# A change to a kernel

A Trainium2 kernel in raw Bass. Each change is traced through the code before it is run; then its result is given, and at the end why.

## The inputs

From the reference program:

~~~python
kernel_name = 'mk_sandwich_d1_jaxref_r4_61a4e9'
~~~

The reference program's inputs, by name, type and shape:

~~~text
L0_attn_x: float32 [8, 512, 256]
L0_attn_W_in: float32 [256, 1024]
L0_attn_b_in: float32 [1024]
L0_attn_conv_w: float32 [512, 1, 4]
L0_attn_conv_b: float32 [512]
L0_attn_W_bc: float32 [512, 1024]
L0_attn_b_bc: float32 [1024]
L0_attn_log_decay: float32 [512]
L0_attn_W_out: float32 [512, 256]
L0_attn_b_out: float32 [256]
L0_ffn_attention_mask: float32 [4, 1, 1024, 1024]
L0_ffn_position_ids: int32 [4, 1024]
L0_ffn_router_w: float32 [256, 1]
L0_ffn_router_b: float32 [1]
L0_ffn_wq: float32 [256, 256]
L0_ffn_wk: float32 [256, 256]
L0_ffn_wv: float32 [256, 256]
L0_ffn_wo: float32 [256, 256]
L0_ffn_w1: float32 [256, 1024]
L0_ffn_w2: float32 [1024, 256]
L0_ffn_ln1: float32 [256]
L0_ffn_ln2: float32 [256]
~~~

## The kernel

This version passes the check below. Parts that the changes do not touch are left out, as marked.

~~~python
from contextlib import ExitStack
import numpy as np
import concourse.bass as bass
from concourse import mybir
P = 128
NB, NT, D = 8, 512, 256
DI, TAPS = 512, 4
H, HD, F = 16, 16, 1024
NP_ROWS, S_TAB = 4, 1024
SLOTS = int(0.125 * NT)
KC = SLOTS - 1
TT = NT // P
KD, KI, KF = D // P, DI // P, F // P
PAIRS = NB // 2
# ... lines 15 to 24 left out
C_W, C_UNSEL, C_COS, C_SIN, C_MROW, C_OROW = D, D + 1, D + 2, D + 10, D + 18, D + 19
PAY = D + 20
TCW = PAY - C_COS
HALF = HD // 2
K_ID, K_TRI, K_IOTA, K_INV, K_MROW, K_OROW, K_HEAD, K_SEL = 0, 128, 640, 704, 712, 744, 776, 784
K_ALL = 785
# ... lines 31 to 53 left out
        self.sem, self.n, self.index = sem, len(events), {e: k + 1 for k, e in enumerate(events)}
    def at(self, rep, event=None):
        return rep * self.n + (self.index[event] if event is not None else self.n)
def began(rep):
    return not isinstance(rep, int) or rep >= 0
def build(nc, x, W_in, b_in, conv_w, conv_b, W_bc, b_bc, log_decay, W_out, b_out, mask, pos, router_w,
          router_b, wq, wk, wv, wo, w1, w2, ln1, ln2, consts, out):
    ctx = ExitStack()
    with ctx:
        def sb(name, shape, dt=F32):
            return ctx.enter_context(nc.sbuf_tensor(name, [P] + list(shape), dt))
        def semaphore(name):
            return ctx.enter_context(nc.semaphore(name))
        def signal(name, events):
            return Signal(semaphore(name), events)
        WinH, WinL = sb("WinH", [KD, 2 * DI], F32R), sb("WinL", [KD, 2 * DI], F32R)
        WbcH, WbcL = sb("WbcH", [KI, 2 * DI], F32R), sb("WbcL", [KI, 2 * DI], F32R)
        WoutH, WoutL = sb("WoutH", [KI, D], F32R), sb("WoutL", [KI, D], F32R)
        Wqkv, Wo = sb("Wqkv", [KD, 3 * D]), sb("Wo", [KD, D])
        W1, W2 = sb("W1", [KD, F]), sb("W2", [KF, D])
        K = sb("K", [K_ALL])
# ... lines 75 to 77 left out
        rw, bout, rb = sb("rw", [D]), sb("bout", [D]), sb("rb", [1])
        decay, hbin, vbias = sb("decay", [KI]), sb("hbin", [KI]), sb("vbias", [KI])
        tokc = sb("tokc", [NB, TT, TCW])
        X = sb("X", [2, TT, D])
        LNH, LNL = sb("LNH", [KD, NT], F32R), sb("LNL", [KD, NT], F32R)
        U = sb("U", [2, TAPS - 1 + NT])
        V = sb("V", [2, NT])
        S = sb("S", [2, NT])
        SH, SL = sb("SH", [KI, NT], F32R), sb("SL", [KI, NT], F32R)
        G = sb("G", [KI, NT])
        Y = sb("Y", [2, NT])
# ... lines 89 to 91 left out
        YH, YL = sb("YH", [KI, NT], F32R), sb("YL", [KI, NT], F32R)
        A = sb("A", [TT, D])
        HB = sb("HB", [TT, D])
        XR, junk = HB, HB[:, 0:2, :].rearrange("p i d -> p (i d)")
        pay = sb("pay", [2, TT, PAY])
        onehot = sb("onehot", [2, TT, SLOTS])
# ... lines 98 to 101 left out
        nge, tie, rank = sb("nge", [TT]), sb("tie", [TT]), sb("rank", [TT])
# ... lines 103 to 124 left out
        idx = sb("idx", [2], U32)
# ... lines 126 to 133 left out
        bank = [ctx.enter_context(nc.psum_tensor(f"bank{i}", [P, 512], F32)) for i in range(8)]
# ... lines 135 to 137 left out
        x_in, xr_in, out_stored, mask_in, scattered = (semaphore(n) for n in (
# ... lines 139 to 141 left out
        set_pool = signal("set_pool", ["wbc"])
# ... lines 143 to 145 left out
        T4, C4 = range(TT), range(KI)
# ... lines 147 to 153 left out
        u_out = signal("u_out", [f"{k}{c}" for c in C4 for k in "uv"])
        g_out = signal("g_out", [f"g{c}" for c in C4])
        conv = signal("conv", [f"{c}{j}" for c in C4 for j in range(TAPS - 1)])
        s_hi, s_lo = signal("s_hi", [f"{k}{c}" for c in C4 for k in ("", "r")]), signal("s_lo", [f"{c}" for c in C4])
        wbc = signal("wbc", [f"{k}{c}" for c in C4 for k in "bc"])
        b_out_ = signal("b_out", [f"{c}" for c in C4])
        ssm = signal("ssm", [f"{k}{c}" for c in C4 for k in ("scan", "c", "y")])
        y_hi, y_lo = signal("y_hi", [f"{c}" for c in C4]), signal("y_lo", [f"{c}" for c in C4])
        wout = signal("wout", [f"{i}" for i in T4])
        post = signal("post", [f"a{i}" for i in T4] + [f"{k}{i}" for k in ("as", "aa") for i in T4] + ["ave", "aneg"]
# ... lines 164 to 170 stand in the diff
        bpe = signal("slots_pe", ["gather", "hnT", "maskT", "qk", "v", "mask", "qkT", "s0", "s1", "at0", "at1", "pv",
                                  "oT", "wo", "hn2T", "w1a", "w1b", "w2"])
        bact = signal("slots_act", ["gs", "hnT", "hnTT0", "hnTT1", "v00", "v01", "v10", "v11", "ms", "qT", "exp", "at0", "oT", "hn2T",
                                    "ge0", "ge1"])
        bdve = signal("slots_dve", ["idx", "st", "ag", "ve", "hs", "ss", "ssve", "hn", "mt", "r1", "r2", "r3", "q1",
                                    "q2", "kb0", "kb1", "sc0", "sc1", "max", "sub", "at1", "rden", "on", "x1s",
                                    "ss2", "ss2ve", "hn2", "x2", "ws", "ho", "f", "fst", "fag", "fve", "fn", "os"])
        bpool = signal("slots_roots", ["h", "hn", "hn2", "f"])
        x_rows = x.rearrange("b (i p) d -> b p i d", p=P)
        out_rows = out.rearrange("b (i p) d -> b p i d", p=P)
# ... lines 181 to 195 stand in the diff
            for step in ROW:
                name, k = step
                if name in BEFORE:
                    if not first:
                        do(name, t - 1, 1 - q, k)
                elif name in NEXT:
                    if not last:
# ... lines 203 to 212 stand in the diff
            do("pre_n", 0, 0, 0)
            do("turn", 0, 0, 0)
# ... lines 215 to 227 stand in the diff
            return isinstance(t, int) and t == n
        @block.sync
        def _(sp):
            sp.dma_start(K[:, :], consts).then_inc(s_k, 16)
            sp.dma_start(X[:, 0], x_rows[0]).then_inc(x_in, 16)
            sp.dma_start(rawin, W_in.rearrange("(k p) n -> p k n", p=P)).then_inc(s_win, 16)
            for v, r, n in ((b_in, R_BIN, 8), (b_bc, R_BBC, 8), (conv_b, R_CB, 4), (log_decay, R_LD, 4),
                            (ln1, R_LN1, 2), (ln2, R_LN2, 2)):
                sp.dma_start(rows[r:r + n, :], v.rearrange("(r p) -> r p", p=P)).then_inc(s_vec, 16)
            sp.dma_start(posi[0:16, :], pos[:, 0:NT].rearrange("b (i p) -> b i p", p=P)).then_inc(s_vec, 16)
            sp.dma_start(convw[:, :, :], conv_w.rearrange("(c p) o j -> p c (o j)", p=P)).then_inc(s_vec, 16)
            sp.dma_start(rw[:, :], router_w.rearrange("d o -> o d").to_broadcast([P, D])).then_inc(s_vec, 16)
            sp.dma_start(bout[:, :], b_out.rearrange("(o d) -> o d", o=1).to_broadcast([P, D])).then_inc(s_vec, 16)
            sp.dma_start(rb[:, :], router_b.rearrange("(o d) -> o d", o=1).to_broadcast([P, 1])).then_inc(s_vec, 16)
            sp.dma_start(rawbc, W_bc.rearrange("(k p) n -> p k n", p=P)).then_inc(s_wbc, 16)
            sp.dma_start(rawout, W_out.rearrange("(k p) n -> p k n", p=P)).then_inc(s_wout, 16)
            sp.dma_start(X[:, 1], x_rows[1]).then_inc(x_in, 16)
            for j, w in enumerate((wq, wk, wv)):
                sp.dma_start(Wqkv[:, :, j * D:(j + 1) * D], w.rearrange("(k p) n -> p k n", p=P)).then_inc(s_wb, 16)
            sp.dma_start(Wo[:, :, :], wo.rearrange("(k p) n -> p k n", p=P)).then_inc(s_wb, 16)
            sp.dma_start(W1[:, :, :], w1.rearrange("(k p) n -> p k n", p=P)).then_inc(s_wb, 16)
            sp.dma_start(W2[:, :, :], w2.rearrange("(k p) n -> p k n", p=P)).then_inc(s_wb, 16)
            def residual(t):
                if began(t - 1):
                    sp.wait_ge(ranked.sem, ranked.at(t - 1))
                sp.dma_start(XR[:, :, :], x_rows[t]).then_inc(xr_in, 16)
            def next_x(t, q):
                if began(t - 2):
                    sp.wait_ge(turned.sem, turned.at(t - 2))
# ... lines 257 to 263 stand in the diff
            store(0)
            residual(1)
            with sp.Fori(1, PAIRS - 1) as p:
# ... lines 267 to 278 left out
            sp.wait_ge(out_stored, 16 * NB)
            sp.wait_ge(scattered, 16 * PAIRS)
        @block.tensor
        def _(pe):
            def split_product(o, wh, wl, ah, al, n_k, w_cols, a_cols, done, weights_move):
                n = 0
                for k in range(n_k):
                    for w, a in ((wh, ah), (wh, al), (wl, ah)):
                        ws, as_ = w[:, k, w_cols], a[:, k, a_cols]
                        l, r = (as_, ws) if weights_move else (ws, as_)
                        mm = pe.matmul(o, l, r, start=(n == 0), stop=(n == 3 * n_k - 1))
                        n += 1
                mm.then_inc(done, 1)
# ... lines 292 to 296 left out
            def turn(t, q, k):
                if k == 0:
# ... lines 299 to 301 left out
                    if not is_row(t, 1):
                        if began(t - 3):
                            pe.wait_ge(ranked.sem, ranked.at(t - 3, "tie3"))
                    if began(t - 1):
                        pe.wait_ge(ln_lo.sem, ln_lo.at(t - 1))
                else:
                    pe.wait_ge(ln_hi.sem, ln_hi.at(t, "k0"))
                    pe.wait_ge(ln_lo.sem, ln_lo.at(t, "k0"))
# ... lines 310 to 322 stand in the diff
                    elif j == 1 and began(t - 1):
                        pe.wait_ge(ssm.sem, ssm.at(t - 1, f"c{c + 2}"))
                elif j == 0:
                    pe.wait_ge(u_out.sem, u_out.at(t, f"v{c - 2}"))
                else:
                    pe.wait_ge(g_out.sem, g_out.at(t, f"g{c - 2}"))
# ... lines 329 to 368 stand in the diff
                if is_row(t, NB - 1) or is_row(t, NB - 2):
                    if began(t - 1):
                        pe.wait_ge(ranked.sem, ranked.at(t - 1))
                else:
                    pe.wait_ge(ln_lo.sem, ln_lo.at(t + 2))
                for i in T4:
                    pe.transpose(TURN[:, i * P:(i + 1) * P],
# ... lines 376 to 382 stand in the diff
                        mm = pe.matmul(B5[half_rows[q], 0:PAY], onehot[:, q, i, :], pay[:, q, i, :],
                                       start=(i == 0), stop=(i == TT - 1))
                mm.then_inc(bpe.sem, 1)
            def b2(r):
# ... lines 387 to 389 left out
                mm.then_inc(bpe.sem, 1)
# ... lines 391 to 393 left out
                mm.then_inc(bpe.sem, 1)
            def b3(r):
# ... lines 396 to 410 left out
            def b4(r):
# ... lines 412 to 415 left out
            def b5(r):
# ... lines 417 to 428 left out
            def b6(r):
# ... lines 430 to 435 left out
            def b7(r):
# ... lines 437 to 444 left out
                pe.wait_ge(bdve.sem, bdve.at(r, "on"))
# ... lines 446 to 448 left out
            def b9(r):
# ... lines 450 to 458 left out
            def b11(r):
                pe.wait_ge(bact.sem, bact.at(r, "hn2T"))
                for m in range(KF):
# ... lines 462 to 464 left out
                    if m % 4 == 3:
                        mm.then_inc(bpe.sem, 1)
            def b12(r):
# ... lines 468 to 470 left out
                mm.then_inc(bpe.sem, 1)
            B = [b1, b2, b3, b4, b5, b6, b7, b8, b9, b10, b11, b12]
            def do(name, t, q, k):
# ... lines 474 to 484 stand in the diff
                    B[k - 1](t)
            run_all(pe, do)
        @block.scalar
        def _(act):
            act.wait_ge(s_win, 16)
            act.copy(WinH[:, :, :], rawin).then_inc(set_act.sem, 1)
            flat = tokc[:, :, :, :].rearrange("p b i c -> p (b i) c")
            def setup_more():
                act.wait_ge(set_dve.sem, set_dve.at(0, "cols"))
                act.activation(decay[:, :], cols[:, R_LD:R_LD + KI], ACT.Exp).then_inc(set_act.sem, 1)
                act.mul(hbin[:, :], cols[:, R_BIN + KI:R_BIN + 2 * KI], 0.5).then_inc(set_act.sem, 1)
                act.wait_ge(s_wbc, 16)
                act.copy(WbcH[:, :, :], rawbc).then_inc(set_act.sem, 1)
                act.wait_ge(s_wout, 16)
                act.mul(WoutH[:, :, :], rawout, 0.5).then_inc(set_act.sem, 1)
            def trig():
                act.wait_ge(set_dve.sem, set_dve.at(0, "ang16"))
                act.activation(flat[:, :, HALF:2 * HALF], ang, ACT.Sin).then_inc(set_act.sem, 1)
                act.activation(flat[:, :, 0:HALF], red, ACT.Sin).then_inc(set_act.sem, 1)
# ... lines 504 to 510 left out
            def post_n(t):
                act.wait_ge(roots_post.sem, roots_post.at(t, "ma"))
                scale_tiles(1, lambda i: A[:, i, :], lambda i: A[:, i, :], scaled)
            def post_h(t, q):
                act.wait_ge(roots_post.sem, roots_post.at(t, "mx1"))
                scale_tiles(2, lambda i: HB[:, i, :], lambda i: pay[:, q, i, 0:D], scaled)
            def post_z(t):
                act.wait_ge(roots_post.sem, roots_post.at(t, "h"))
                act.wait_ge(scaled.sem, scaled.at(t, "h3"))
                act.wait_ge(post.sem, post.at(t, "w3"))
                for i in T4:
                    act.activation(A[:, i, :], HB[:, i, :], ACT.Copy, scale=rs[:, 3, i:i + 1]).then_inc(scaled.sem, 1)
            def turn(t, k):
                act.wait_ge(turned.sem, turned.at(t, f"t{k}"))
# ... lines 525 to 531 stand in the diff
                        act.wait_ge(s_hi.sem, s_hi.at(t - 1, f"r{c + 2}"))
                else:
# ... lines 534 to 542 stand in the diff
                if c >= 2:
                    act.wait_ge(s_lo.sem, s_lo.at(t, f"{c - 2}"))
                elif began(t - 1):
                    act.wait_ge(s_lo.sem, s_lo.at(t - 1, f"{c + 2}"))
                act.activation(S[:, c % 2, :], V[:, c % 2, :], ACT.Silu).then_inc(s_hi.sem, 1)
# ... lines 548 to 569 stand in the diff
                if began(t - 1):
                    act.wait_ge(wout.sem, wout.at(t - 1))
                act.copy(YH[:, c, :], Y[:, c % 2, :]).then_inc(y_hi.sem, 1)
            def b1(r):
                act.wait_ge(bpe.sem, bpe.at(r, "gather"))
                act.copy(GS, B5[:, 0:PAY]).then_inc(bact.sem, 1)
            def b2(r):
                act.wait_ge(bpe.sem, bpe.at(r, "hnT"))
                act.copy(HT, B6[:, 0:D].rearrange("p (k n) -> p k n", k=KD)).then_inc(bact.sem, 1)
                for k in range(KD):
                    act.copy(HTT[:, k, :, :].rearrange("p q (e n) -> p q e n", e=2),
                             B6[:, k * P:(k + 1) * P].rearrange("p (q n) -> p q n", q=2).unsqueeze(2)
                             .to_broadcast([P, 2, 2, SLOTS])).then_inc(bact.sem, 1)
            def b3(r):
                act.wait_ge(bpe.sem, bpe.at(r, "v"))
# ... lines 585 to 588 left out
                act.wait_ge(bpe.sem, bpe.at(r, "mask"))
                act.copy(MS, B7[:, 0:SLOTS]).then_inc(bact.sem, 1)
            def b4(r):
                act.wait_ge(bpe.sem, bpe.at(r, "qkT"))
                act.copy(QT, B5[:, 0:D].rearrange("p (k n) -> p k n", k=KD)).then_inc(bact.sem, 1)
            def b5(r):
# ... lines 595 to 597 left out
            def b6(r):
                act.wait_ge(bpe.sem, bpe.at(r, "at0"))
                act.copy(AT[:, 0:4, :], B6[:, :].rearrange("p (h n) -> p h n", h=4)).then_inc(bact.sem, 1)
            def b7(r):
                act.wait_ge(bpe.sem, bpe.at(r, "oT"))
                act.copy(HT, B6[:, 0:D].rearrange("p (k n) -> p k n", k=KD)).then_inc(bact.sem, 1)
            def b8(r):
                act.wait_ge(bpe.sem, bpe.at(r, "hn2T"))
                act.copy(HT, B6[:, 0:D].rearrange("p (k n) -> p k n", k=KD)).then_inc(bact.sem, 1)
            def b9(r):
                for g in range(2):
                    act.wait_ge(bpe.sem, bpe.at(r, "w1a" if g == 0 else "w1b"))
                    act.activation(GE[:, 4 * g:4 * g + 4, :], bank[6 + g][:, :].rearrange("p (h n) -> p h n", h=4),
                                   ACT.Gelu_apprx_tanh).then_inc(bact.sem, 1)
            AT_STEP = {1: b1, 2: b2, 3: b3, 4: b4, 5: b5, 6: b6, 8: b7, 10: b8, 11: b9}
            def do(name, t, q, k):
                if name == "turn":
                    turn(t, k)
# ... lines 616 to 626 stand in the diff
                    pre_n(t, q)
                elif name == "post_n":
                    post_n(t)
                elif name == "post_h":
                    post_h(t, q)
# ... lines 632 to 640 stand in the diff
        @block.gpsimd
        def _(pool):
            def root(which, sig, rep, event, done, root_event, mean=True):
                pool.wait_ge(sig.sem, sig.at(rep, event))
                pool.tensor_tensor(rs[:, which, :], ve[:, which, :], half[:, :], ALU.pow).then_inc(done.sem, 1)
                if mean:
                    pool.wait_ge(done.sem, done.at(rep, root_event))
                    pool.tensor_tensor(negr[:, which, :], neg[:, which, :], rs[:, which, :], ALU.mult).then_inc(done.sem, 1)
            def setup_pool():
                pool.wait_ge(set_act.sem, set_act.at(0, "wbc"))
                pool.tensor_tensor(WbcL[:, :, :], rawbc, WbcH[:, :, :].bitcast(F32), ALU.subtract).then_inc(set_pool.sem, 1)
            def slo(t, c):
                pool.wait_ge(s_hi.sem, s_hi.at(t, f"r{c}"))
                pool.tensor_tensor(SL[:, c, :], S[:, c % 2, :], SH[:, c, :].bitcast(F32), ALU.subtract).then_inc(s_lo.sem, 1)
            def ylo(t, c):
                pool.wait_ge(y_hi.sem, y_hi.at(t, f"{c}"))
                pool.tensor_tensor(YL[:, c, :], Y[:, c % 2, :], YH[:, c, :].bitcast(F32), ALU.subtract).then_inc(y_lo.sem, 1)
# ... lines 658 to 676 stand in the diff
                pool.tensor_tensor(brs[:, :], bve[:, :], bhalf, ALU.pow).then_inc(bpool.sem, 1)
            def b1(r):
                broot(r, "ve")
# ... lines 680 to 682 left out
            def b13(r):
                broot(r, "fve")
                pool.wait_ge(bdve.sem, bdve.at(r, "os"))
                pool.wait_ge(out_stored, (r * 2 + 1) * 16 + 16)
# ... lines 687 to 693 stand in the diff
                elif name == "turn" and k == 1 and is_row(t, 0):
                    setup_pool()
                elif name == "silu":
                    slo(t, k)
                elif name == "yhi":
                    ylo(t, k)
                elif name == "post_a":
                    post_a(t, q)
                elif name == "post_n":
                    post_n(t, q)
                elif name == "post_x":
                    root(2, post, t, "xneg", roots_post, "x1")
                    root(3, post, t, "hve", roots_post, "h", mean=False)
                elif name == "post_z":
                    post_z(t, q)
                elif name == "slots":
                    if k == 1:
                        pair[0] = t + 1
                        b1(t)
                    elif k == 9:
                        broot(t, "ss2ve")
                    elif k == 13:
                        b13(t)
# ... lines 717 to 719 left out
        def _(dve):
# ... lines 721 to 728 left out
            def setup_first():
# ... lines 730 to 736 left out
                setup(dve.tensor_tensor(vbias[:, :], vbias[:, :], cols[:, R_CB:R_CB + KI], ALU.add))
            def setup_more():
                dve.wait_ge(set_act.sem, set_act.at(0, "edecay"))
                setup(dve.tensor_scalar(decay[:, :], decay[:, :], 1.0, None, ALU.add))
                setup(dve.reciprocal(decay[:, :], decay[:, :]))
                dve.wait_ge(set_act.sem, set_act.at(0, "wout"))
                setup(dve.scalar_tensor_tensor(WoutL[:, :, :].rearrange("p k n -> p (k n)"),
                                               big[:, 6144:7168], 0.5,
# ... lines 745 to 751 stand in the diff
                pb = tpos[:, :].unsqueeze(2).to_broadcast([P, NB * TT, HALF])
                fb = K[:, K_INV:K_INV + HALF].unsqueeze(1).to_broadcast([P, NB * TT, HALF])
                setup(dve.tensor_tensor(ang, pb, fb, ALU.mult))
                for shift, dst in ((0.25, red), (0.0, ang)):
                    setup(dve.tensor_scalar(trn, ang, 1.0 / TWO_PI, shift, ALU.mult, ALU.add))
                    setup(dve.tensor_scalar(trn, trn, MAGIC, None, ALU.add))
                    setup(dve.tensor_scalar(trn, trn, MAGIC, None, ALU.subtract))
                    src = ang
                    for part in (PI_A, PI_B, PI_C, PI_D):
                        setup(dve.scalar_tensor_tensor(dst, trn, -part, src, ALU.mult, ALU.add))
                        src = dst
                setup(dve.tensor_scalar(red, red, float(np.pi / 2), None, ALU.add))
                setup(dve.tensor_copy(tokc[:, :, :, C_MROW - C_COS],
# ... lines 765 to 783 stand in the diff
                for i in T4:
                    dve.bn_aggr(mv[:, which, i, :], stats[:, which, i, :]).then_inc(sig.sem, 1)
                dve.wait_ge(sig.sem, sig.at(t, f"{tag[1]}3"))
                dve.tensor_scalar(ve[:, which, :], mv[:, which, :, 1], eps, None, ALU.add).then_inc(sig.sem, 1)
                dve.tensor_scalar(neg[:, which, :], mv[:, which, :, 0], -1.0, None, ALU.mult).then_inc(sig.sem, 1)
            def pre_s(t, q):
                dve.wait_ge(x_in, t * 16 + 16)
                statistics(0, pre, t, ("st", "ag"), lambda i: X[:, q, i, :], 1e-5, "ve")
            def turn(t, k):
                dve.wait_ge(ln_hi.sem, ln_hi.at(t, f"k{k}"))
                dve.tensor_tensor(LNL[:, k, :], TURN[:, :], LNH[:, k, :].bitcast(F32), ALU.subtract).then_inc(ln_lo.sem, 1)
            def convolve(t, c):
                for j in range(TAPS - 1):
                    if j == 0:
                        dve.wait_ge(u_out.sem, u_out.at(t, f"v{c}"))
                    else:
                        dve.wait_ge(conv.sem, conv.at(t, f"{c}{j - 1}"))
                    dve.scalar_tensor_tensor(V[:, c % 2, :], U[:, c % 2, j:j + NT], convw[:, c, j:j + 1],
                                             V[:, c % 2, :], ALU.mult, ALU.add).then_inc(conv.sem, 1)
            def scan(t, c):
# ... lines 804 to 820 stand in the diff
                    dve.wait_ge(out_stored, (t - 1) * 16 + 16)
# ... lines 822 to 834 stand in the diff
                dve.tensor_tensor(ve[:, 3, :], ve[:, 3, :], rs[:, 2, :], ALU.mult).then_inc(post.sem, 1)
                dve.wait_ge(post.sem, post.at(t, "v2"))
                dve.tensor_scalar(ve[:, 3, :], ve[:, 3, :], 1e-5, None, ALU.add).then_inc(post.sem, 1)
            def post_h(t, q):
                for i in T4:
                    dve.wait_ge(scaled.sem, scaled.at(t, f"h{i}"))
                    dve.tensor_tensor_reduce(out=A[:, i, :], in0=HB[:, i, :], in1=rw[:, :], scale=1.0, scalar=0.0,
# ... lines 842 to 852 stand in the diff
                                      accum_out=nge[:, i:i + 1]).then_inc(ranked.sem, 1)
                    dve.wait_ge(ranked.sem, ranked.at(t, f"nge{i}"))
# ... lines 855 to 867 stand in the diff
            def b1(r):
                dve.wait_ge(bact.sem, bact.at(r, "gs"))
                link(dve.tensor_copy(idx[:, :], GS[:, C_MROW:C_OROW + 1]), r, "idx")
# ... lines 871 to 887 left out
            def b2(r):
                dve.wait_ge(bpe.sem, bpe.at(r, "maskT"))
                link(dve.tensor_copy(MT, B7[:, :].rearrange("p (k n) -> p k n", k=TT)), r, "mt")
            def b3(r):
# ... lines 892 to 903 left out
            def b4(r):
# ... lines 905 to 912 left out
            def b5(r):
# ... lines 914 to 924 left out
            def b6(r):
                dve.wait_ge(bpe.sem, bpe.at(r, "at1"))
                dve.tensor_copy(AT[:, 4:8, :], B7[:, :].rearrange("p (h n) -> p h n", h=4)).then_inc(bdve.sem, 1)
            def b7(r):
# ... lines 929 to 933 left out
            def b9(r):
                dve.wait_ge(bpe.sem, bpe.at(r, "wo"))
                link(dve.tensor_tensor(X1S, B5[:, 0:D], HS, ALU.add), r, "x1s")
                rms(r, X1S, "ss2", "hn2")
            def b12(r):
                dve.wait_ge(bpe.sem, bpe.at(r, "w2"))
# ... lines 940 to 942 left out
                link(dve.scalar_tensor_tensor(FS, X1S, bws[:, 0:1], FS, ALU.mult, ALU.add), r, "f")
# ... lines 944 to 947 left out
                link(dve.tensor_scalar(bve[:, :], bmv[:, 1:2], 1e-5, None, ALU.add), r, "fve")
            def b13(r):
# ... lines 950 to 956 stand in the diff
                    pre_s(t, q)
                    if is_row(t, 0):
# ... lines 959 to 981 stand in the diff
_INS = ["L0_attn_x", "L0_attn_W_in", "L0_attn_b_in", "L0_attn_conv_w", "L0_attn_conv_b", "L0_attn_W_bc",
        "L0_attn_b_bc", "L0_attn_log_decay", "L0_attn_W_out", "L0_attn_b_out", "L0_ffn_attention_mask",
# ... lines 984 to 997 left out
~~~

## The check

Each version is built for the chip and then run in the instruction-level simulator with its race detector on. The run must end, and the outputs must be finite and agree with the reference within bounds. A version can fail by a data race, a semaphore race, a deadlock, NaN or inf, wrong values, a read of memory that it has not written, or a refusal by the build. The simulator fills memory that was never written with NaN and refuses most reads of bytes that still belong to an earlier tile.

## Change 1, to the kernel above

~~~diff
--- before.py
+++ after.py
@@ -164,7 +164,7 @@
                       + [f"{k}{i}" for k in ("xs", "xg") for i in T4] + ["xve", "xneg"] + ["v1", "v2", "hve"]
                       + [f"w{i}" for i in T4] + ["wb"])
         scaled = signal("scaled", [f"{k}{i}" for k in "nhz" for i in T4])
-        x1_out = signal("x1_out", ["tokc", "x1", "out"])
+        x1_out = signal("x1_out", ["tokc"] + [f"{k}{i}" for k in ("x1", "out") for i in T4])
         wrow = signal("wrow", [f"{i}" for i in T4])
         ranked = signal("ranked", [f"{k}{i}" for i in T4 for k in ("nge", "tie")] + ["rank", "unsel"]
                         + [f"hot{i}" for i in T4])
@@ -181,15 +181,20 @@
         mask_rows = mask.rearrange("b o s (h c) -> (b o s h) c", c=NT)
         out_flat = out.rearrange("b n d -> (b n) d")
         block = ctx.enter_context(nc.Block())
+        def u_pair(c, q):
+            return (c + q) % 2
+        def out_pair(q):
+            return 1 - q
+        def b_pair(c, q):
+            return (c + 1 + q) % 2
         ROW = [("u", 0), ("g", 0), ("u", 1), ("g", 1), ("silu", 0), ("u", 2), ("g", 2), ("silu", 1), ("pre_s", 0),
                ("u", 3), ("g", 3), ("silu", 2), ("out_of", 0), ("silu", 3), ("pre_n", 0), ("post_a", 0),
-               ("b", 0), ("c", 0), ("turn", 0), ("post_n", 0), ("b", 1), ("yhi", 0), ("c", 1), ("turn", 1),
-               ("post_x", 0), ("b", 2), ("yhi", 1), ("c", 2), ("post_h", 0), ("b", 3), ("yhi", 2), ("post_z", 0),
-               ("c", 3), ("yhi", 3), ("spread", 0), ("rank", 0)]
-        GATHER_AFTER = ("rank", 0)
-        SLOT_STEPS = {("u", 1): (2,), ("g", 2): (3,), ("out_of", 0): (4,), ("b", 0): (5,),
-                      ("b", 1): (6,), ("c", 1): (7,), ("b", 2): (8,), ("c", 2): (9,), ("b", 3): (10,),
-                      ("c", 3): (11,), ("rank", 0): (12, 13)}
+               ("b", 0), ("post_n", 0), ("c", 0), ("turn", 0), ("b", 1), ("post_x", 0), ("yhi", 0), ("c", 1),
+               ("turn", 1), ("post_h", 0), ("b", 2), ("post_z", 0), ("spread", 0), ("yhi", 1), ("c", 2), ("rank", 0),
+               ("b", 3), ("yhi", 2), ("rank", 1), ("c", 3), ("yhi", 3)]
+        SLOT_STEPS = {1: {("g", 0): (1,), ("g", 2): (2,), ("out_of", 0): (3,), ("b", 0): (4,), ("b", 1): (5,),
+                          ("c", 1): (6,), ("b", 2): (7,), ("c", 2): (8,), ("b", 3): (9,), ("c", 3): (10,)},
+                      0: {("u", 1): (11,), ("g", 2): (12,), ("out_of", 0): (13,), ("c", 1): (14,)}}
         NEXT = ("pre_s", "pre_n", "turn")
         BEFORE = ("out_of", "post_a", "post_n", "post_x", "post_h", "post_z", "spread", "rank")
         def run_row(do, t, q, r=None, first=False, last=False):
@@ -203,10 +208,8 @@
                         do(name, t + 1, 1 - q, k)
                 else:
                     do(name, t, q, k)
-                if r is not None and q == 0 and step == GATHER_AFTER:
-                    do("slots", r, 0, 1)
-                if r is not None and q == 1:
-                    for n in SLOT_STEPS.get(step, ()):
+                if r is not None:
+                    for n in SLOT_STEPS[q].get(step, ()):
                         do("slots", r, 0, n)
         def run_all(eng, do):
             do("pre_s", 0, 0, 0)
@@ -215,13 +218,18 @@
             do("turn", 0, 0, 1)
             run_row(do, 0, 0, first=True)
             run_row(do, 1, 1)
+            run_row(do, 2, 0)
             with eng.Fori(1, PAIRS - 1) as p:
-                run_row(do, p * 2, 0, r=p - 1)
                 run_row(do, p * 2 + 1, 1, r=p - 1)
-            run_row(do, NB - 2, 0, r=PAIRS - 2)
+                run_row(do, p * 2 + 2, 0, r=p - 1)
             run_row(do, NB - 1, 1, r=PAIRS - 2, last=True)
-            for name in BEFORE:
-                do(name, NB - 1, 1, 0)
+            for name, k in [("out_of", 0), ("slots", 11), ("post_a", 0), ("post_n", 0), ("slots", 12), ("post_x", 0),
+                            ("post_h", 0), ("spread", 0), ("slots", 13), ("post_z", 0), ("rank", 0), ("rank", 1),
+                            ("slots", 14)]:
+                if name == "slots":
+                    do(name, PAIRS - 2, 0, k)
+                else:
+                    do(name, NB - 1, 1, k)
             for n in range(1, 14):
                 do("slots", PAIRS - 1, 0, n)
         def is_row(t, n):
@@ -257,7 +265,7 @@
                 sp.wait_ge(pre.sem, pre.at(t - 1, "st0"))
                 sp.dma_start(X[:, q], x_rows[t]).then_inc(x_in, 16)
             def store(t):
-                sp.wait_ge(x1_out.sem, x1_out.at(t, "out"))
+                sp.wait_ge(x1_out.sem, x1_out.at(t))
                 sp.dma_start(out_rows[t], A[:, :, :]).then_inc(out_stored, 16)
             residual(0)
             next_x(2, 0)
@@ -310,13 +318,13 @@
                 for i in T4:
                     mm = pe.transpose(TURN[:, i * P:(i + 1) * P], X[:, q, i, k * P:(k + 1) * P], ident)
                 mm.then_inc(turned.sem, 1)
-            def into(t, c, j):
+            def into(t, q, c, j):
                 if c == 0 and j == 0:
                     pe.wait_ge(ln_hi.sem, ln_hi.at(t))
                     pe.wait_ge(ln_lo.sem, ln_lo.at(t))
                     if is_row(t, 0):
                         pe.wait_ge(set_dve.sem, set_dve.at(0, "win"))
-                b = 2 * (c % 2) + j
+                b = 2 * u_pair(c, q) + j
                 if c < 2:
                     if j == 0 and began(t - 1):
                         pe.wait_ge(b_out_.sem, b_out_.at(t - 1, f"{c + 2}"))
@@ -329,40 +337,38 @@
                 m = 4 * j + c
                 split_product(bank[b][:, :], WinH, WinL, LNH, LNL, KD, slice(m * P, (m + 1) * P),
                               slice(0, NT), win.sem, False)
-            def out_of(t):
+            def out_of(t, q):
                 pe.wait_ge(y_lo.sem, y_lo.at(t))
+                b = 2 * out_pair(q)
                 for i in T4:
                     if i % 2 == 0:
-                        if not is_row(t, NB - 1):
-                            if i == 0:
-                                pe.wait_ge(u_out.sem, u_out.at(t + 1, "v2"))
-                            else:
-                                pe.wait_ge(g_out.sem, g_out.at(t + 1, "g2"))
+                        if is_row(t, NB - 1):
+                            pe.wait_ge(ssm.sem, ssm.at(t, "c2"))
+                        elif i == 0:
+                            pe.wait_ge(u_out.sem, u_out.at(t + 1, "v2"))
                         else:
-                            pe.wait_ge(ssm.sem, ssm.at(t, "c3"))
-                            pe.wait_ge(b_out_.sem, b_out_.at(t))
-                    split_product(bank[i // 2][:, (i % 2) * D:(i % 2 + 1) * D], WoutH, WoutL, YH, YL, KI,
+                            pe.wait_ge(g_out.sem, g_out.at(t + 1, "g2"))
+                    split_product(bank[b + i // 2][:, (i % 2) * D:(i % 2 + 1) * D], WoutH, WoutL, YH, YL, KI,
                                   slice(0, D), slice(i * P, (i + 1) * P), wout.sem, True)
-            def bc(t, c, j):
+            def bc(t, q, c, j):
                 if c == 0 and j == 0:
                     pe.wait_ge(s_hi.sem, s_hi.at(t))
                     pe.wait_ge(s_lo.sem, s_lo.at(t))
                     if is_row(t, 0):
                         pe.wait_ge(set_pool.sem, set_pool.at(0, "wbc"))
-                b = 2 * (c % 2) + j
-                if c == 0 and not is_row(t, 0):
+                if c == 0 and j == 0:
+                    pe.wait_ge(u_out.sem, u_out.at(t, "v3"))
+                elif c == 0:
+                    pe.wait_ge(g_out.sem, g_out.at(t, "g3"))
+                elif c == 1:
                     if began(t - 1):
                         pe.wait_ge(post.sem, post.at(t - 1, "a3" if j else "a1"))
-                elif c < 2 and j == 0:
-                    pe.wait_ge(u_out.sem, u_out.at(t, f"v{2 + c}"))
-                elif c < 2:
-                    pe.wait_ge(g_out.sem, g_out.at(t, f"g{2 + c}"))
                 elif j == 0:
                     pe.wait_ge(b_out_.sem, b_out_.at(t, f"{c - 2}"))
                 else:
                     pe.wait_ge(ssm.sem, ssm.at(t, f"c{c - 2}"))
                 m = 4 * j + c
-                split_product(bank[b][:, :], WbcH, WbcL, SH, SL, KI, slice(m * P, (m + 1) * P),
+                split_product(bank[2 * b_pair(c, q) + j][:, :], WbcH, WbcL, SH, SL, KI, slice(m * P, (m + 1) * P),
                               slice(0, NT), wbc.sem, False)
             def spread(t, q):
                 pe.wait_ge(post.sem, post.at(t, "wb"))
@@ -376,7 +382,7 @@
                                  pay[:, q, i, C_W:C_W + 1].to_broadcast([P, P]), ident).then_inc(wrow.sem, 1)
             half_rows = [slice(0, 64), slice(64, 128)]
             def b1(r):
-                pe.wait_ge(x1_out.sem, x1_out.at(r * 2 + 1, "x1"))
+                pe.wait_ge(x1_out.sem, x1_out.at(r * 2 + 1, "x13"))
                 pe.wait_ge(ranked.sem, ranked.at(r * 2 + 1))
                 for q in range(2):
                     for i in T4:
@@ -474,11 +480,11 @@
                 if name == "turn":
                     turn(t, q, k)
                 elif name in "ug":
-                    into(t, k, "ug".index(name))
+                    into(t, q, k, "ug".index(name))
                 elif name == "out_of":
-                    out_of(t)
+                    out_of(t, q)
                 elif name in "bc":
-                    bc(t, k, "bc".index(name))
+                    bc(t, q, k, "bc".index(name))
                 elif name == "spread":
                     spread(t, q)
                 elif name == "slots" and k <= len(B):
@@ -525,7 +531,7 @@
                 if began(t - 1):
                     act.wait_ge(win.sem, win.at(t - 1))
                 act.copy(LNH[:, k, :], TURN[:, :]).then_inc(ln_hi.sem, 1)
-            def u(t, c):
+            def u(t, q, c):
                 act.wait_ge(win.sem, win.at(t, f"u{c}"))
                 if c < 2:
                     if began(t - 1):
@@ -534,9 +540,9 @@
                     act.wait_ge(s_hi.sem, s_hi.at(t, f"r{c - 2}"))
                 if is_row(t, 0) and c == 0:
                     act.wait_ge(set_dve.sem, set_dve.at(0, "vbias"))
-                act.activation(U[:, c % 2, TAPS - 1:], bank[2 * (c % 2)][:, :], ACT.Identity,
+                act.activation(U[:, c % 2, TAPS - 1:], bank[2 * u_pair(c, q)][:, :], ACT.Identity,
                                bias=cols[:, R_BIN + c:R_BIN + c + 1]).then_inc(u_out.sem, 1)
-                act.activation(V[:, c % 2, :], bank[2 * (c % 2)][:, :], ACT.Identity, bias=vbias[:, c:c + 1],
+                act.activation(V[:, c % 2, :], bank[2 * u_pair(c, q)][:, :], ACT.Identity, bias=vbias[:, c:c + 1],
                                scale=convw[:, c, TAPS - 1:TAPS]).then_inc(u_out.sem, 1)
             def silu(t, c):
                 act.wait_ge(conv.sem, conv.at(t, f"{c}2"))
@@ -548,22 +554,22 @@
                 if began(t - 1):
                     act.wait_ge(wbc.sem, wbc.at(t - 1))
                 act.activation(SH[:, c, :], V[:, c % 2, :], ACT.Silu).then_inc(s_hi.sem, 1)
-            def gate(t, c):
+            def gate(t, q, c):
                 act.wait_ge(win.sem, win.at(t, f"g{c}"))
                 if is_row(t, 0) and c == 0:
                     act.wait_ge(set_act.sem, set_act.at(0, "hbin"))
                 if began(t - 1):
                     act.wait_ge(ssm.sem, ssm.at(t - 1, f"y{c}"))
-                act.activation(G[:, c, :], bank[2 * (c % 2) + 1][:, :], ACT.Tanh, bias=hbin[:, c:c + 1],
+                act.activation(G[:, c, :], bank[2 * u_pair(c, q) + 1][:, :], ACT.Tanh, bias=hbin[:, c:c + 1],
                                scale=0.5).then_inc(g_out.sem, 1)
-            def bout_(t, c):
+            def bout_(t, q, c):
                 act.wait_ge(wbc.sem, wbc.at(t, f"b{c}"))
                 if c >= 2:
                     act.wait_ge(y_lo.sem, y_lo.at(t, f"{c - 2}"))
                 else:
                     if began(t - 1):
                         act.wait_ge(y_lo.sem, y_lo.at(t - 1, f"{c + 2}"))
-                act.activation(Y[:, c % 2, :], bank[2 * (c % 2)][:, :], ACT.Identity,
+                act.activation(Y[:, c % 2, :], bank[2 * b_pair(c, q)][:, :], ACT.Identity,
                                bias=cols[:, R_BBC + c:R_BBC + c + 1]).then_inc(b_out_.sem, 1)
             def yhi(t, c):
                 act.wait_ge(ssm.sem, ssm.at(t, f"y{c}"))
@@ -616,11 +622,9 @@
                     if is_row(t, 0) and k == 1:
                         setup_more()
                 elif name == "u":
-                    u(t, k)
+                    u(t, q, k)
                 elif name == "g":
-                    gate(t, k)
-                    if is_row(t, 0) and k == 3:
-                        trig()
+                    gate(t, q, k)
                 elif name == "silu":
                     silu(t, k)
                 elif name == "pre_n":
@@ -632,9 +636,11 @@
                 elif name == "post_z":
                     post_z(t)
                 elif name == "b":
-                    bout_(t, k)
+                    bout_(t, q, k)
                 elif name == "yhi":
                     yhi(t, k)
+                    if is_row(t, 0) and k == 3:
+                        trig()
                 elif name == "slots" and k in AT_STEP:
                     AT_STEP[k](t)
             run_all(act, do)
@@ -658,19 +664,21 @@
             def post_a(t, q):
                 if q == 0 and not is_row(t, 0):
                     if began((t // 2 if isinstance(t, int) else pair[0]) - 1):
-                        pool.wait_ge(bpe.sem, bpe.at((t // 2 if isinstance(t, int) else pair[0]) - 1, "mask"))
+                        pool.wait_ge(bpe.sem, bpe.at((t // 2 if isinstance(t, int) else pair[0]) - 1, "gather"))
                 if is_row(t, 0):
                     pool.wait_ge(set_act.sem, set_act.at(0, "cos"))
                     pool.wait_ge(set_dve.sem, set_dve.at(0, "rows"))
                 pool.tensor_copy(pay[:, q, :, C_COS:PAY], tokc[:, t, :, :]).then_inc(x1_out.sem, 1)
                 root(1, post, t, "aneg", roots_post, "a")
             def post_n(t, q):
-                pool.wait_ge(scaled.sem, scaled.at(t, "n3"))
                 pool.wait_ge(xr_in, t * 16 + 16)
-                pool.tensor_tensor(pay[:, q, :, 0:D], A[:, :, :], XR[:, :, :], ALU.add).then_inc(x1_out.sem, 1)
+                for i in T4:
+                    pool.wait_ge(scaled.sem, scaled.at(t, f"n{i}"))
+                    pool.tensor_tensor(pay[:, q, i, 0:D], A[:, i, :], XR[:, i, :], ALU.add).then_inc(x1_out.sem, 1)
             def post_z(t, q):
-                pool.wait_ge(scaled.sem, scaled.at(t, "z3"))
-                pool.tensor_tensor(A[:, :, :], A[:, :, :], pay[:, q, :, 0:D], ALU.add).then_inc(x1_out.sem, 1)
+                for i in T4:
+                    pool.wait_ge(scaled.sem, scaled.at(t, f"z{i}"))
+                    pool.tensor_tensor(A[:, i, :], A[:, i, :], pay[:, q, i, 0:D], ALU.add).then_inc(x1_out.sem, 1)
             pair = [None]
             def broot(r, event):
                 pool.wait_ge(bdve.sem, bdve.at(r, event))
@@ -687,7 +695,6 @@
                 pool.tensor_tensor(spare[:, 1:2], bhalf, bhalf, ALU.mult)
                 pool.indirect_dma_start(out_flat, bass.IndirectOffsetOnAxis(ap=idx[:, 1:2], axis=0),
                                         OS, None).then_inc(scattered, 16)
-                pool.wait_ge(scattered, r * 16 + 16)
             def do(name, t, q, k):
                 if name == "pre_s":
                     root(0, pre, t, "neg", roots, "x")
@@ -745,7 +752,6 @@
                                                WoutH[:, :, :].rearrange("p k n -> p (k n)").bitcast(F32),
                                                ALU.mult, ALU.subtract))
             def setup_tokens():
-                dve.wait_ge(set_pool.sem, set_pool.at(0))
                 last_row = tpos[:, (NP_ROWS - 1) * TT:NP_ROWS * TT].unsqueeze(1)
                 rest = tpos[:, NP_ROWS * TT:].rearrange("p (b i) -> p b i", i=TT)
                 setup(dve.tensor_copy(rest, last_row.to_broadcast([P, NB - NP_ROWS, TT])))
@@ -765,19 +771,23 @@
                                       K[:, K_MROW:K_MROW + NB * TT].rearrange("p (b i) -> p b i", i=TT)))
                 setup(dve.tensor_copy(tokc[:, :, :, C_OROW - C_COS],
                                       K[:, K_OROW:K_OROW + NB * TT].rearrange("p (b i) -> p b i", i=TT)))
+            def setup_slots():
                 dve.wait_ge(s_wb, 16 * 6)
                 for k in range(KD):
                     setup(dve.tensor_scalar(Wqkv[:, k, :], Wqkv[:, k, :], cols[:, R_LN1 + k:R_LN1 + k + 1], None, ALU.mult))
                 for k in range(KD):
                     setup(dve.tensor_scalar(W1[:, k, :], W1[:, k, :], cols[:, R_LN2 + k:R_LN2 + k + 1], None, ALU.mult))
+                dve.wait_ge(set_pool.sem, set_pool.at(0))
                 setup(dve.memset(VB, 0.0))
                 setup(dve.memset(VB[0:64, :, :, HD:HD + 1], 1.0))
                 setup(dve.memset(VB[64:128, :, :, VW + HD:VW + HD + 1], 1.0))
                 setup(dve.memset(SC, 0.0))
             def carry():
                 dve.memset(spare[:, 0:1], 0.0)
-            def statistics(which, sig, t, tag, src, eps, name):
+            def statistics(which, sig, t, tag, src, eps, name, x1=False):
                 for i in T4:
+                    if x1:
+                        dve.wait_ge(x1_out.sem, x1_out.at(t, f"x1{i}"))
                     dve.bn_stats(stats[:, which, i, :], src(i)).then_inc(sig.sem, 1)
                 dve.wait_ge(sig.sem, sig.at(t, f"{tag[0]}3"))
                 carry()
@@ -804,17 +814,17 @@
                 dve.wait_ge(b_out_.sem, b_out_.at(t, f"{c}"))
                 dve.tensor_tensor_scan(Y[:, c % 2, :], decay[:, c:c + 1].to_broadcast([P, NT]), Y[:, c % 2, :], 0.0,
                                        ALU.mult, ALU.add).then_inc(ssm.sem, 1)
-            def c_and_gate(t, c):
+            def c_and_gate(t, q, c):
                 dve.wait_ge(wbc.sem, wbc.at(t, f"c{c}"))
                 dve.wait_ge(ssm.sem, ssm.at(t, f"scan{c}"))
-                dve.scalar_tensor_tensor(Y[:, c % 2, :], bank[2 * (c % 2) + 1][:, :],
+                dve.scalar_tensor_tensor(Y[:, c % 2, :], bank[2 * b_pair(c, q) + 1][:, :],
                                          cols[:, R_BBC + KI + c:R_BBC + KI + c + 1], Y[:, c % 2, :],
                                          ALU.add, ALU.mult).then_inc(ssm.sem, 1)
                 dve.wait_ge(g_out.sem, g_out.at(t, f"g{c}"))
                 dve.wait_ge(ssm.sem, ssm.at(t, f"c{c}"))
                 dve.scalar_tensor_tensor(Y[:, c % 2, :], G[:, c, :], 1.0, Y[:, c % 2, :],
                                          ALU.add, ALU.mult).then_inc(ssm.sem, 1)
-            def post_a(t):
+            def post_a(t, q):
                 if is_row(t, 0):
                     dve.wait_ge(set_act.sem, set_act.at(0, "cos"))
                 if began(t - 1):
@@ -822,13 +832,12 @@
                 for i in T4:
                     if i % 2 == 0:
                         dve.wait_ge(wout.sem, wout.at(t, f"{i + 1}"))
-                    dve.tensor_tensor(A[:, i, :], bank[i // 2][:, (i % 2) * D:(i % 2 + 1) * D], bout[:, :],
+                    dve.tensor_tensor(A[:, i, :], bank[2 * out_pair(q) + i // 2][:, (i % 2) * D:(i % 2 + 1) * D], bout[:, :],
                                       ALU.add).then_inc(post.sem, 1)
                 dve.wait_ge(post.sem, post.at(t, "a3"))
                 statistics(1, post, t, ("as", "aa"), lambda i: A[:, i, :], 1e-5, "ave")
             def post_x(t, q):
-                dve.wait_ge(x1_out.sem, x1_out.at(t, "x1"))
-                statistics(2, post, t, ("xs", "xg"), lambda i: pay[:, q, i, 0:D], 1e-5, "xve")
+                statistics(2, post, t, ("xs", "xg"), lambda i: pay[:, q, i, 0:D], 1e-5, "xve", x1=True)
                 dve.wait_ge(roots_post.sem, roots_post.at(t, "x1"))
                 dve.tensor_tensor(ve[:, 3, :], mv[:, 2, :, 1], rs[:, 2, :], ALU.mult).then_inc(post.sem, 1)
                 dve.wait_ge(post.sem, post.at(t, "v1"))
@@ -842,11 +851,12 @@
                                              op0=ALU.mult, op1=ALU.add, accum_out=rank[:, i:i + 1]).then_inc(post.sem, 1)
                 dve.wait_ge(post.sem, post.at(t, "w3"))
                 dve.tensor_scalar(pay[:, q, :, C_W], rank[:, :], rb[:, 0:1], None, ALU.add).then_inc(post.sem, 1)
-            def rank_(t, q):
+            def rank_(t, q, half_):
                 w = lambda i: pay[:, q, i, C_W:C_W + 1]
-                dve.wait_ge(wrow.sem, wrow.at(t))
-                dve.wait_ge(scaled.sem, scaled.at(t))
-                for i in T4:
+                if half_ == 0:
+                    dve.wait_ge(wrow.sem, wrow.at(t))
+                    dve.wait_ge(scaled.sem, scaled.at(t))
+                for i in (2 * half_, 2 * half_ + 1):
                     if i:
                         dve.wait_ge(ranked.sem, ranked.at(t, f"tie{i - 1}"))
                     dve.tensor_scalar(junk[:, :], TURN[:, :], w(i), None, ALU.is_ge, ALU.add,
@@ -855,13 +865,14 @@
                     n = NT - P * i
                     dve.scalar_tensor_tensor(junk[:, 0:n], TURN[:, P * i:NT], w(i), K[:, K_TRI:K_TRI + n],
                                              ALU.is_equal, ALU.mult, accum_out=tie[:, i:i + 1]).then_inc(ranked.sem, 1)
-                dve.wait_ge(ranked.sem, ranked.at(t, "tie3"))
-                dve.tensor_tensor(rank[:, :], nge[:, :], tie[:, :], ALU.subtract).then_inc(ranked.sem, 1)
-                dve.tensor_scalar(pay[:, q, :, C_UNSEL], nge[:, :], float(KC), None, ALU.is_gt).then_inc(ranked.sem, 1)
-                dve.wait_ge(ranked.sem, ranked.at(t, "rank"))
-                for i in T4:
-                    dve.tensor_scalar(onehot[:, q, i, :], K[:, K_IOTA:K_IOTA + SLOTS], rank[:, i:i + 1], None,
-                                      ALU.is_equal).then_inc(ranked.sem, 1)
+                if half_ == 1:
+                    dve.wait_ge(ranked.sem, ranked.at(t, "tie3"))
+                    dve.tensor_tensor(rank[:, :], nge[:, :], tie[:, :], ALU.subtract).then_inc(ranked.sem, 1)
+                    dve.tensor_scalar(pay[:, q, :, C_UNSEL], nge[:, :], float(KC), None, ALU.is_gt).then_inc(ranked.sem, 1)
+                    dve.wait_ge(ranked.sem, ranked.at(t, "rank"))
+                    for i in T4:
+                        dve.tensor_scalar(onehot[:, q, i, :], K[:, K_IOTA:K_IOTA + SLOTS], rank[:, i:i + 1], None,
+                                          ALU.is_equal).then_inc(ranked.sem, 1)
             def link(ins, r, event):
                 ins.then_inc(bdve.sem, 1)
                 dve.wait_ge(bdve.sem, bdve.at(r, event))
@@ -950,7 +961,9 @@
                 dve.wait_ge(bpool.sem, bpool.at(r, "f"))
                 link(dve.tensor_scalar(FS, FS, bmv[:, 0:1], brs[:, 0:1], ALU.subtract, ALU.mult), r, "fn")
                 dve.tensor_tensor(OS, FS, GS[:, 0:D], ALU.add).then_inc(bdve.sem, 1)
-            AT_STEP = {1: b1, 2: b2, 3: b3, 4: b4, 5: b5, 6: b6, 7: b7, 9: b9, 12: b12, 13: b13}
+            def b14(r):
+                dve.wait_ge(scattered, r * 16 + 16)
+            AT_STEP = {1: b1, 2: b2, 3: b3, 4: b4, 5: b5, 6: b6, 7: b7, 9: b9, 12: b12, 13: b13, 14: b14}
             pair = [None]
             def do(name, t, q, k):
                 if name == "pre_s":
@@ -959,23 +972,26 @@
                         setup_first()
                 elif name == "turn":
                     turn(t, k)
+                    if is_row(t, 1) and k == 1:
+                        setup_tokens()
                 elif name == "u":
                     convolve(t, k)
                     if is_row(t, 0) and k == 3:
                         setup_more()
-                        setup_tokens()
                 elif name == "b":
+                    if is_row(t, 1) and k == 0:
+                        setup_slots()
                     scan(t, k)
                 elif name == "c":
-                    c_and_gate(t, k)
+                    c_and_gate(t, q, k)
                 elif name == "post_a":
-                    post_a(t)
+                    post_a(t, q)
                 elif name == "post_x":
                     post_x(t, q)
                 elif name == "post_h":
                     post_h(t, q)
                 elif name == "rank":
-                    rank_(t, q)
+                    rank_(t, q, k)
                 elif name == "slots" and k in AT_STEP:
                     AT_STEP[k](t)
             run_all(dve, do)
~~~

### Trace

1. Hunks in order.
- `x1_out` grows from 3 to 9 events: tokc, x10..x13, out0..out3.
- `u_pair`, `out_pair` and `b_pair` choose PSUM pairs (banks 0/1 or 2/3) by row parity q.
- `ROW` is reordered and rank split in two. `SLOT_STEPS` spreads slot steps 1..10 over q=1 rows and 11..14 over q=0 rows.
- Row 2 is peeled, the loop runs rows 2p+1 and 2p+2, and the tail list is new.
- `store` waits for the whole of `x1_out`. PE and ACT take banks from q.
- `trig` moves to yhi 3 of row 0. Pool waits "gather" instead of "mask", and post_n/post_z go per tile.
- Pool's `scattered` wait moves to a DVE `b14`.
- Token setup moves to turn(1,1) without its `set_pool` wait. `setup_slots` is split off at b0 of row 1.

2. Row coverage. Rows 0, 1, 2 are static; the loop with p=1,2 gives 3,4,5,6; then comes row 7 and the tail for row 7's late half. r=p-1 gives slots 0 in rows 3/4 and 1 in rows 5/6. Slots 2 take row 7 plus the tail (11 to 14), and slots 3 run 1..13 last. Step 14 is missing for r=3, but SP still has `sp.wait_ge(scattered, 16 * PAIRS)`. Every row and step occurs once.

3. PSUM within row t, parity q. u0,u2 use pair q; u1,u3 use pair 1-q. out_of(t-1) has parity 1-q, so `out_pair` gives q, last used by u2/g2; its waits are `u_out.at(t + 1, "v2")` and g2 in that row's naming. b0/c0 use 1-q, last used by u3/g3; the waits are v3 and g3. b1/c1 use pair q after post a1 (tiles 0,1, first bank) and a3 (second). b2/b3 wait b_out and c of c-2, in the same pair. All match.

4. Row edges. The next row's u0 uses pair 1-q, held by b2, and waits `b_out_` index c+2=2; its g0 waits c2. u1 lands on b3's pair q and waits 3. In row 0, b1 has no post wait and uses pair 0, last read for v2/g2. PE already waited v3 and g3 for b0/c0, and ACT's increments come in order, so those reads are over. Tail out_of(7) has q=1 and uses pair 0, last held by b2/c2 (b_pair(2,1)=0). It waits ssm "c2", which follows scan 2, which follows b_out 2. No conflict between engines remains there.

5. TURN bank. spread(t) runs in row t+1 after both turns of t+2 and waits `ln_lo.at(t + 2)`; t=5 in row 6 waits row 7's value, which exists. t=6 is static in row 7 and takes the ranked branch. turn(t) waits tie3 of t-3, so both rank halves are read before the overwrite.

6. Could the new order wait on something later in the common order? bout(2) waits y_lo 0, and yhi 0 stands before b2. b3 waits y_lo 1, and yhi 1 precedes it. u2/u3 follow silu 0/1. b1 needs post a1/a3, and post_a is earlier. post_x follows post_n, post_h follows post_x, spread follows post_h. rank 0 needs z3 and wrow, both earlier. In the tail, spread precedes post_z but needs only "wb" and ranked(6). Pool's b13 before post_z needs os, which DVE issues after post_h, needing nothing from post_z. out_stored for row 5 was reached in row 6. No cycle in the printed lines.

7. Per-tile `x1_out`. Pool waits n{i}, increments x1{i}; DVE waits `x1{i}` before each bn_stats. The gather waits "x13", value 9(2r+1)+5, after row 2r's nine. store waits 9(t+1). ACT's post_h writes HB (= XR) only after mx1, which needs all four statistics and therefore all four x1 tiles. ACT scales A tile i+1 while Pool reads tile i, so the bytes are disjoint.

8. Does waiting "gather" instead of "mask" free something early? Pool then writes pay[:,0] columns C_COS.. and 0:D for row 2p. The gather reads pay. The mask product's operands are left out; the likely other reader is onehot, which DVE writes in rank(2p), after slot step 6 where DVE waited "at1", an event past "mask". The same holds for C_UNSEL. pair[0]=t+1=p gives gather of p-1, set by step 1 at g0, before post_a. In row 7, 6//2-1=2 is also right.

9. Scatter wait. idx and OS must survive scatter r. b14(r) stands at c1 of row 2r+4; DVE's b1(r+1), rewriting idx, is in row 2r+5; OS is rewritten later still. ACT's GS write for r+1 needs the gather, which needs ranked(2r+3), issued after b14 in the loop. In the tail rank 1 precedes step 14, so GS of r=3 may be written while scatter 2 flies. It reads OS and idx, and DVE writes idx after b14. Whether OS shares GS's bytes stands in left-out lines. The Trainium skill, on DMA ordering, asks for the completion semaphore at its full count; 16r+16 is that, and scatter r+1 is issued only after b14(r) through os.

10. Token setup without `set_pool`. ang, red and trn may lie in the raw weight area. At turn(1,1) of row 0 DVE has passed c0, which waited wbc "c0"; PE issued that after `pe.wait_ge(set_pool.sem, ...)`. Pool's read of rawbc is thus finished. DVE's order first/more/tokens/slots keeps the signal indices, and ACT's trig still follows wout. trig at yhi 3 waits ang16, which DVE issues earlier. Pool post_a(0) waits cos and rows, both produced in row 0. setup_slots comes after DVE post_a(0), which waited "cos", so trig's reads of any shared bytes are over. The weights are scaled in row 1 and slots first start in row 3, behind ranked(1).

11. Slot banks. PE gather(r+1) writes B5 after ranked(2r+3); DVE read "w2" from B5 at g2 or in the tail before rank. GS is last read in DVE b13, also before rank 1. ge0/ge1 were read before w2. onehot[:,0] is rewritten only in row 2r+3, after gather r.

12. SP loop lines are left out; store(2p-1) and residual(2p) depend on row 2p, and next_x(2p+2) is needed in row 2p+1, so a previously working order still fits.

13. Weighing. No fault was found. The riskiest accesses are token setup, if its buffers lie over raw weights, closed in that case by the set_pool wait through PE to wbc "c0", and scatter 2 in the tail, closed for idx by b14. The remaining doubt is aliasing in unprinted lines. The forecast is a pass.

Verdict before the run: it passes the check (chance of passing: 80 in 100).

### Result

The version passed the check.

## Why change 1 passed

A near version failed with a data race:

~~~text
RaceCondition: Single-core race (core 0)
WRITE(idx) without proper synchronization with prior op READ(idx) that updates scattered to 48, but this WRITE only waited on scattered >= 32.
Prior Instruction I-3452 :  PL DMACopy out=[dt.float32@out_0_dram_set:[[256, 4096], [1, 256]]] in=[dt.float32@big_set+2580:[[7168, 128], [1, 256]], dt.uint32@idx_set+1:[[2, 128], [1, 1]], R[Pool_last_index_3450]] queue=qPoolDynamic mode=Copy oob_is_err=True cce_op=AluOpType.bypass single_packet=False ant_dge_precooked=False  update:S[scattered]+=16
[cut]
~~~

From that version to this one:

~~~diff
--- before.py
+++ after.py
@@ -195,5 +195,5 @@
         SLOT_STEPS = {1: {("g", 0): (1,), ("g", 2): (2,), ("out_of", 0): (3,), ("b", 0): (4,), ("b", 1): (5,),
                           ("c", 1): (6,), ("b", 2): (7,), ("c", 2): (8,), ("b", 3): (9,), ("c", 3): (10,)},
-                      0: {("u", 1): (11,), ("g", 2): (12,), ("out_of", 0): (13,)}}
+                      0: {("u", 1): (11,), ("g", 2): (12,), ("out_of", 0): (13,), ("c", 1): (14,)}}
         NEXT = ("pre_s", "pre_n", "turn")
         BEFORE = ("out_of", "post_a", "post_n", "post_x", "post_h", "post_z", "spread", "rank")
@@ -225,5 +225,6 @@
             run_row(do, NB - 1, 1, r=PAIRS - 2, last=True)
             for name, k in [("out_of", 0), ("slots", 11), ("post_a", 0), ("post_n", 0), ("slots", 12), ("post_x", 0),
-                            ("post_h", 0), ("spread", 0), ("slots", 13), ("post_z", 0), ("rank", 0), ("rank", 1)]:
+                            ("post_h", 0), ("spread", 0), ("slots", 13), ("post_z", 0), ("rank", 0), ("rank", 1),
+                            ("slots", 14)]:
                 if name == "slots":
                     do(name, PAIRS - 2, 0, k)
@@ -695,5 +696,4 @@
                 pool.indirect_dma_start(out_flat, bass.IndirectOffsetOnAxis(ap=idx[:, 1:2], axis=0),
                                         OS, None).then_inc(scattered, 16)
-                pool.wait_ge(scattered, r * 16 + 16)
             def do(name, t, q, k):
                 if name == "pre_s":
@@ -962,5 +962,7 @@
                 link(dve.tensor_scalar(FS, FS, bmv[:, 0:1], brs[:, 0:1], ALU.subtract, ALU.mult), r, "fn")
                 dve.tensor_tensor(OS, FS, GS[:, 0:D], ALU.add).then_inc(bdve.sem, 1)
-            AT_STEP = {1: b1, 2: b2, 3: b3, 4: b4, 5: b5, 6: b6, 7: b7, 9: b9, 12: b12, 13: b13}
+            def b14(r):
+                dve.wait_ge(scattered, r * 16 + 16)
+            AT_STEP = {1: b1, 2: b2, 3: b3, 4: b4, 5: b5, 6: b6, 7: b7, 9: b9, 12: b12, 13: b13, 14: b14}
             pair = [None]
             def do(name, t, q, k):
~~~

The easiest place to break is the tail, where the scatter for r=2 may still be reading `idx[:, 1:2]` when DVE's `b1(3)` runs `dve.tensor_copy(idx[:, :], GS[:, C_MROW:C_OROW + 1])`. That scatter brings `scattered` to 48. In this version DVE runs `b14(2)`, `dve.wait_ge(scattered, r * 16 + 16)`, before that write.

The near version waited for 48 too, but on Pool. In the loop that was enough: Pool's later `post_a` and `post_n` feed ACT and DVE, so DVE inherits the wait. In its tail only `post_z` follows on Pool between step 13 and the slot steps of r=3, and nothing before DVE's `b1(3)` waits for the "out" events. The gather needs only `x13` and `ranked`. The message shows exactly this: the write had inherited `scattered >= 32` from r=1, not 48. The message names the READ, I-3452; that the WRITE is DVE's `b1(3)` is likely, since its line is cut.

In the loop, `("c", 1): (14,)` puts the wait in row 2r+4, ahead of `b1(r+1)` in row 2r+5, so removing Pool's wait costs nothing. The deciding rule comes from the message: the overwriting engine must itself be ordered after the DMA's count. The Trainium skill's page on DMA adds that only the full increment of 16 means a DMA has finished.

The trace in hindsight. Step 9 decided the case: it placed `b14(r)` before DVE's rewrite of `idx`, in the loop and in the tail, with count 16r+16. Step 13 ranked token setup first among the risks, yet also named the scatter for r=2. Step 9 left open whether `OS` shares bytes with `GS`, whose early write for r=3 it had noticed. The pass shows the simulator met no such conflict. Step 8's reader of `onehot`, the banks in step 11 and the SP loop in step 12 rested on left-out lines. The passing run raised no fault there, which settles nothing about the chip.

To carry over. When a reordered tail leaves a DMA's completion wait on one engine and the next overwrite of its index or source on another, check that the overwriting engine waits for the full count, directly or through a later signal, in the last trip as well as in the loop.
